# A change to a kernel

A Trainium2 kernel in raw Bass. Each change is traced through the code before it is run; then its result is given, and at the end why.

## The inputs

From the reference program:

~~~python
kernel_name = 'mk_audio_tower_d2_tok_audfeat1024_r4_d8234e'
~~~

The reference program's inputs, by name, type and shape:

~~~text
x: float32 [64, 1, 750]
L0_tok_w1: float32 [32, 1, 15]
L0_tok_b1: float32 [32]
L0_tok_w2: float32 [64, 32, 7]
L0_tok_b2: float32 [64]
L0_tok_w3: float32 [256, 64, 9]
L0_tok_b3: float32 [256]
L0_tok_w4: float32 [256, 8, 3]
L0_tok_b4: float32 [256]
L0_tok_w5: float32 [256, 256, 1]
L0_tok_b5: float32 [256]
L0_tok_rope_freqs: float32 [8]
L0_tok_norm_w: float32 [256]
L0_attn_W_attn: float32 [1536, 256]
L0_attn_W_proj: float32 [256, 1024]
L0_ffn_gate_w: float32 [16, 256]
L0_ffn_w1: float32 [16, 256, 1024]
L0_ffn_w2: float32 [16, 1024, 256]
L1_attn_W_attn: float32 [256, 768]
L1_attn_W_proj: float32 [256, 256]
L1_ffn_gate_w: float32 [8, 256]
L1_ffn_w13_weight: float32 [8, 1024, 256]
L1_ffn_w2_weight: float32 [8, 256, 512]
~~~

## The kernel

This version passes the check below. Parts that the changes do not touch are left out, as marked.

~~~python
import math
from contextlib import ExitStack
import numpy as np
import concourse.bass as bass
from concourse import mybir
P = 128
B, T = 64, 5
N = B * T
NP = 384
NT = NP // P
D = 256
C1, C2 = 32, 64
G1 = 24
TAPS = 39
POS1 = 94
M2 = 12
HEADS, HD = 16, 16
SETS = 4
E0, F0, CAP = 16, 1024, 26
SLOT = 32
E1, F1 = 8, 512
PAIRS = T * (T + 1) // 2
OFF = [sum(T - i for i in range(d)) for d in range(T)]
LN_EPS, RMS_EPS = 1e-5, 1e-8
SCALE = 1.0 / math.sqrt(HD)
TWO_PI_HI, TWO_PI_LO = 6.28125, 2 * math.pi - 6.28125
ROUND = 1.5 * 2.0 ** 23
FAR = 4096.0
W0_COLS = 2 * F0 + (F0 // P) * D
W1_COLS = 2 * 2 * F1 + (F1 // P) * D
PIECE = W1_COLS // (F1 // P)
GATE_UP = ((1, 2), (3, 4), (5, 0))
SHARE_BANK = (6, 7, 5, 0)
FIRST, REST = slice(0, 4 * SLOT), slice(4 * SLOT, E0 * SLOT)
RING = 8
WARM = [9, 6, 4, 13, 5, 30, 18, 3, 5, 0, 2, 3, 5, 3, 5, 12, 6, 6, 0, 0, 0, 2]
CB1, CB2, CB3, CB4, CB5, CNW, CFR, NVEC = 0, 1, 2, 4, 6, 8, 10, 11
K_ID, K_IND, K_REV16, K_E32, K_REV8, K_REV4, K_SLOT, K_KEY, K_T = 0, 128, 256, 272, 288, 296, 300, 304, 307
NCONST = 312
def audio_tower(nc: bass.Bass, a: dict, out: bass.AP):
    f32, bf16 = mybir.dt.float32, mybir.dt.bfloat16
    ALU, ACT, AX = mybir.AluOpType, mybir.ActivationFunctionType, mybir.AxisListType
    with ExitStack() as ctx:
        def sb(name, cols, dt=f32):
            return ctx.enter_context(nc.sbuf_tensor(name, [P, cols], dt))
        def sem(name):
            return ctx.enter_context(nc.semaphore(name))
        bank = [ctx.enter_context(nc.psum_tensor(f"bank{i}", [P, 512], f32)) for i in range(8)]
        ring_a = sb("ring_a", RING // 2 * W0_COLS)
        vec = sb("vec", NVEC)
        const = sb("const", NCONST)
        with ExitStack() as first:
            w_conv12, w_qkv0 = (first.enter_context(nc.sbuf_tensor(name, [P, cols], f32))
                                for name, cols in (("w_conv12", P + 3 * P), ("w_qkv0", 2 * 12 * P)))
        f32r = mybir.dt.float32r
        with ExitStack() as first:
            lane_to = first.enter_context(nc.sbuf_tensor("lane_to", [P, P * HD], f32r))
# ... lines 58 to 60 left out
        w_qkv1, w_proj1 = extra[:, 0:2 * 6 * P], extra[:, 2 * 6 * P:2 * 6 * P + 2 * D]
        w_gates = sb("w_gates", 2 * (E0 + E1))
        mean_w = sb("mean_w", P)
        key_row = sb("key_row", NP)
        before = sb("before", NT * NP, bf16)
        resid = sb("resid", 2 * NP)
        normed = sb("normed", 2 * NP)
        squares = sb("squares", 2 * NP)
        small = sb("small", 512)
        prob_hi, prob_lo = (sb(f"prob_{part}", 480, f32r) for part in ("hi", "lo"))
        arena = sb("arena", 6880)
        def carve(t, at, *dims):
            n = 1
            for d in dims:
                n *= d
            v = t[:, at:at + n]
            if len(dims) == 1:
                return v
            names = [f"a{i}" for i in range(len(dims))]
            return v.rearrange(f"p ({' '.join(names)}) -> p {' '.join(names)}",
                               **{n: d for n, d in zip(names[1:], dims[1:])})
        with ExitStack() as first:
            ring_b = first.enter_context(nc.sbuf_tensor("ring_b", [P, RING // 2 * W0_COLS], f32))
        PIECES, AHEAD = 8, 4
        w_hi, w_lo = (sb(f"w_{part}", PIECES * PIECE, f32r) for part in ("hi", "lo"))
        NG = 3
        x_hi, x_lo = (sb(f"x_{part}", 2 * N, f32r) for part in ("hi", "lo"))
        act_hi, act_lo = (sb(f"act_{part}", NG * N, f32r) for part in ("hi", "lo"))
        def slot(s):
            if s == RING:
                return extra[:, :]
            ring = (ring_a, ring_b)[s // (RING // 2)]
            return ring[:, s % (RING // 2) * W0_COLS:(s % (RING // 2) + 1) * W0_COLS]
        PREFETCHED = RING + 2
        def home(e):
            return (e, 1) if e < PREFETCHED else (e - PREFETCHED, 2)
        def expert_cols(e, part, at=0, n=2 * F0):
            if home(e)[0] == RING + 1:
                return (extra_up, w_proj0)[part][:, at:at + n]
            return slot(home(e)[0])[:, 2 * F0 * part + at:2 * F0 * part + at + n]
        def piece(parts, k):
            return carve(parts, k % PIECES * PIECE, PIECE)
        def raw_piece(k):
            return carve(ring_a, k // 4 % 4 * W0_COLS + k % 4 * PIECE, PIECE)
        resid_v, squares_v, normed_v = (carve(x, 0, 2, NP) for x in (resid, squares, normed))
        ident = const[:, K_ID:K_ID + P]
        lane_of = carve(const, K_IND, 2, 2, 32)
        w_conv3 = carve(slot(6), 0, 10, D)
        w_conv4 = carve(slot(6), 10 * D, 3, 2, P)
# ... lines 110 to 123 left out
        PRODS = 3
        PARTS = (2, 1)
# ... lines 126 to 135 left out
        x_tok = carve(arena, 4608, NT, D)
        slot_id = arena[:, 2048:2048 + E0 * SLOT]
        place = carve(arena, 3072, NT, E0 * SLOT)
        x_slot = carve(arena, 0, 2, E0 * SLOT)
        inner = [carve(arena, 1024 + i * F0, F0) for i in range(2)]
        inner_t = carve(arena, 3072, F0 // P, P)
# ... lines 142 to 176 left out
        shifted_ready = [sem(f"shifted_ready{l}") for l in range(2)]
        exp_ready = [sem(f"exp_ready{l}") for l in range(2)]
        prob_ready = [sem(f"prob_ready{l}") for l in range(2)]
        vx_ready = [sem(f"vx_ready{l}") for l in range(2)]
        spread_mm = [sem(f"spread_mm{l}") for l in range(2)]
        weighted_ready = [sem(f"weighted_ready{l}") for l in range(2)]
        mixed_pool = [sem(f"mixed_pool{l}") for l in range(2)]
        mixed_dve = [sem(f"mixed_dve{l}") for l in range(2)]
        proj_mm = [sem(f"proj_mm{l}") for l in range(2)]
        logit_mm = [sem(f"logit_mm{l}") for l in range(2)]
        lsub_ready = [sem(f"lsub_ready{l}") for l in range(2)]
        lexp_ready = [sem(f"lexp_ready{l}") for l in range(2)]
        xtok_mm, xtok_ready, onehot_ready, rank_mm, pos_ready, gatew_ready = (
            sem(n) for n in ("xtok_mm", "xtok_ready", "onehot_ready", "rank_mm", "pos_ready", "gatew_ready"))
        place_ready, xslot_mm, xslot_ready, row_mm, wrow_ready, back_ready = (
            sem(n) for n in ("place_ready", "xslot_mm", "xslot_ready", "row_mm", "wrow_ready", "back_ready"))
        ff1_mm, inner_ready, innert_mm, innert_ready, ff2_mm, yslot_ready, combine_mm = (
            sem(n) for n in ("ff1_mm", "inner_ready", "innert_mm", "innert_ready", "ff2_mm", "yslot_ready", "combine_mm"))
        comb_ready, share_mm, gate_mm, silu_ready, act_ready, down_mm = (
            sem(n) for n in ("comb_ready", "share_mm", "gate_mm", "silu_ready", "act_ready", "down_mm"))
        share_ready = [sem(f"share_ready_{bank_of}") for bank_of in (6, 7)]
        final_ready, final_mm, tok_ready = sem("final_ready"), sem("final_mm"), sem("tok_ready")
        dve_step, pool_step = sem("dve_step"), sem("pool_step")
        QKV_TILES = [12, 6]
        QKV_BANKS = 5
        PE_ORDER = [
            [("t", 0), ("t", 1), ("sums",), ("warm", WARM[20]), ("t", 2), ("spread",), ("t", 3), ("t", 4), ("t", 5), ("lanes",), ("t", 6),
             ("s", 0, 0), ("t", 7), ("s", 0, 1), ("t", 8), ("s", 0, 2), ("t", 9), ("s", 0, 3), ("s", 0, 4), ("t", 10), ("t", 11)]
            + [("warm", WARM[18])] + [x for d in range(T) for x in (("s", 1, d), ("warm", WARM[19]))],
            [("t", 0), ("t", 1), ("sums",), ("t", 2), ("spread",), ("t", 3), ("t", 4), ("t", 5), ("lanes",)]
            + [("s", r, d) for r in range(2) for d in range(T)]]
        def qkv_dst(l, i):
            per = 1 + (SETS if l == 0 else 1)
            if i >= 2 * per:
                return values[l][:, i - 2 * per, :]
            r, j = divmod(i, per)
            return k[l][:, r, :] if j == 0 else q[l][:, r, j - 1, :]
        block = ctx.enter_context(nc.Block())
        @block.sync
        def _(sp):
            sp.dma_start(vec[:, :], a["vec"]).then_inc(ld_first, 16)
            sp.dma_start(w_conv12[:, :], a["w_conv12"]).then_inc(ld_first, 16)
            sp.wait_ge(rows_cleared, 1)
            sp.dma_start(windows[0:TAPS, :], a["windows"]).then_inc(ld_first, 16)
            sp.dma_start(const[:, :], a["const"]).then_inc(ld_const, 16)
            sp.dma_start(slot(6)[:, 0:10 * D + 6 * P + 2 * D], a["w_conv345"]).then_inc(ld_conv, 16)
            sp.dma_start(w_qkv0[:, :], a["w_qkv0"]).then_inc(ld_qkv0, 16)
            sp.dma_start(w_proj0[:, :], a["w_proj0"]).then_inc(ld_proj0, 16)
            sp.dma_start(w_gates[:, :], a["w_gates"]).then_inc(ld_gates, 16)
            def load_exp0(e, part):
                sp.dma_start(expert_cols(e, part), a["w_exp0"][e][:, 2 * F0 * part:2 * F0 * (part + 1)])\
                    .then_inc((ld_up, ld_down)[part][home(e)[0]], 16)
            for es in ((0, 1, 2, 3), (4, 5)):
                for part in range(2):
                    for e in es:
                        load_exp0(e, part)
            sp.wait_ge(conv_mm, 11)
            load_exp0(6, 0)
            load_exp0(6, 1)
            sp.wait_ge(qkv_mm[0], 12)
# ... lines 237 to 274 left out
        def _(pool):
# ... lines 276 to 286 left out
            def attention(l, width):
                pool.wait_ge(lane_rstd_ready[l], 1)
                for d in range(T):
                    g.tensor_tensor(score[l][:, OFF[d] * width:(OFF[d] + T - d) * width], lane_rstd[l][:, d * width:T * width],
                                    lane_rstd[l][:, 0:(T - d) * width], ALU.mult).then_inc(factor_ready[l], 1)
                pool.wait_ge(qkv_out[l], QKV_TILES[l])
                for d in range(T):
                    n = (T - d) * B
                    g.tensor_tensor(vx[l][:, :, OFF[d]:OFF[d] + T - d, :].rearrange("p r s b -> p r (s b)"), values[l][:, :, 0:n],
                                    rstd_row[:, 0:n].unsqueeze(1).to_broadcast([P, 2, n]), ALU.mult).then_inc(vx_ready[l], 1)
                w = weighted[l][0].rearrange("p (c s) -> p c s", c=8)
                for part in range(PARTS[l]):
                    n = 8 // PARTS[l]
                    pool.wait_ge(weighted_ready[l], (4, 2)[l] * (part + 1))
                    for d in range(1, T):
                        dst = w[:, part * n:(part + 1) * n, d * width:T * width]
                        g.tensor_tensor(dst, dst, w[:, part * n:(part + 1) * n, OFF[d] * width:(OFF[d] + T - d) * width], ALU.add)\
                            .then_inc(mixed_pool[l], 1)
                        pool.wait_ge(mixed_pool[l], (T - 1) * part + d)
            attention(0, 32)
            pool.wait_ge(proj_mm[0], 2)
            g.iota(slot_id, [[1, E0 * SLOT]], base=1, channel_multiplier=0,
                   allow_small_or_imprecise_dtypes=True).then_inc(slot_ids, 1)
            attention(1, 8)
# ... lines 311 to 321 left out
        def _(act):
# ... lines 323 to 347 left out
            def squares_of(i):
                if i == 0:
                    act.wait_ge(conv_out, 12)
                    act.wait_ge(pads_set, 4)
                    s.activation(resid_v[:, :, 0:N], h5, ACT.Square).then_inc(squares_ready, 1)
                act.wait_ge(centred_ready, i + 1)
                s.activation(squares_v[:, :, 0:N], normed_v[:, :, 0:N], ACT.Square).then_inc(squares_ready, 1)
            def root(i):
                act.wait_ge(var_ready, i + 1)
                s.activation(small[:, 8:14], small[:, 0:6], ACT.Sqrt).then_inc(std_ready, 1)
            def row_out(row):
                act.wait_ge(rstd_row_mm, row)
                s.activation(rstd_row, bank[6][:, 0:N], ACT.Copy).then_inc(row_ready, 1)
            def attention(l):
                squares_of((0, 2)[l])
                w = 32 if l == 0 else 8
                for i in range(QKV_TILES[l]):
                    act.wait_ge(qkv_mm[l], i + 1)
                    s.activation(qkv_dst(l, i), bank[i % QKV_BANKS][:, 0:N], ACT.Copy).then_inc(qkv_out[l], 1)
                    if i == 1:
                        root((0, 2)[l])
                    if i == 2:
                        row_out(l + 1)
                    if i == 5:
                        act.wait_ge(lane_rstd_mm[l], 1)
                        s.activation(lane_rstd[l], bank[5][:, 0:T * w], ACT.Copy).then_inc(lane_rstd_ready[l], 1)
                act.wait_ge(shifted_ready[l], T)
                n = 480 if l == 0 else 120
                s.activation(score[l][:, 0:n], score[l][:, 0:n], ACT.Exp, scale=SCALE / 256).then_inc(exp_ready[l], 1)
                if l == 1:
                    act.wait_ge(ff1_mm, 6)
                s.activation(lane_to[:, :].rearrange("p (l d) -> p l d", d=HD), ident.unsqueeze(2).to_broadcast([P, P, HD]),
                             ACT.Copy).then_inc(lane_ready, 1)
                for d in range(T):
                    act.wait_ge(prob_ready[l], d + 1)
                    at = slice(OFF[d] * w, (OFF[d] + T - d) * w)
                    s.activation(prob_hi[:, at], score[l][:, at], ACT.Copy).then_inc(prob_hi_ready[l], 1)
            def router(l, n):
                act.wait_ge(lsub_ready[l], 1)
                for j in range(NT):
                    s.activation(small[:, 100 + j * n:100 + j * n + n], small[:, 40 + j * n:40 + j * n + n], ACT.Exp,
                                 scale=small[:, 16 + j:17 + j]).then_inc(lexp_ready[l], 1)
            attention(0)
            squares_of(1)
# ... lines 392 to 394 left out
            for j in range(NT):
                s.activation(x_tok[:, j, :], bank[1 + j // 2][:, (j % 2) * D:(j % 2) * D + D], ACT.Copy,
                             scale=small[:, 16 + j:17 + j]).then_inc(xtok_ready, 1)
            router(0, E0)
            act.wait_ge(xslot_mm, 1)
            s.activation(x_slot[:, 0, FIRST], bank[4][:, FIRST], ACT.Copy).then_inc(xslot_ready, 1)
            for e4 in range(E0 // 4):
                if e4 >= 2:
                    act.wait_ge(innert_mm, 2 * (e4 - 1))
# ... lines 404 to 418 left out
            def high_part(k):
                if k % 4 == 0:
                    act.wait_ge(ld_exp1[k // 4 % 4], 16 * (k // 16 + 1))
                if k >= PIECES:
                    act.wait_ge(down_mm, k - PIECES + 1)
                s.activation(piece(w_hi, k), raw_piece(k), ACT.Copy).then_inc(hi_ready, 1)
# ... lines 425 to 434 left out
            def silu(n):
                act.wait_ge(gate_mm, n + 1)
                if n >= NG:
                    act.wait_ge(gshare_ready, n - NG + 1)
                s.activation(gate_out[n % NG], bank[GATE_UP[n % 3][0]][:, 0:N], ACT.Silu).then_inc(silu_ready, 1)
            def high_act(n):
                act.wait_ge(act_ready, n + 1)
                if n >= NG:
                    act.wait_ge(down_mm, n - NG + 1)
                s.activation(act_hi[:, n % NG * N:(n % NG + 1) * N], act_in[n % NG], ACT.Copy).then_inc(acthi_ready, 1)
# ... lines 445 to 457 left out
        def _(dve):
            v = nc.vector
            steps = [0]
            def then(ins):
                steps[0] += 1
                ins.then_inc(dve_step, 1)
                dve.wait_ge(dve_step, steps[0])
            v.memset(windows[32:64, :], 0.0).then_inc(rows_cleared, 1)
            dve.wait_ge(ld_first, 48)
            dve.wait_ge(ld_const, 16)
            angle, turns, over = (carve(small, 16 * i, 2, T) for i in range(2, 5))
            PI = 3.1415925
            v.tensor_scalar(angle[:, 0, :], const[:, K_T:K_T + T], vec[:, CFR:CFR + 1], None, ALU.mult)
            then(v.tensor_scalar(angle[:, 1, :], const[:, K_T:K_T + T], vec[:, CFR:CFR + 1], None, ALU.mult))
            then(v.tensor_scalar(turns, angle, 1 / (2 * math.pi), ROUND, ALU.mult, ALU.add))
            then(v.tensor_scalar(turns, turns, -ROUND, None, ALU.add))
            then(v.scalar_tensor_tensor(out=angle, in0=turns, scalar=-TWO_PI_HI, in1=angle, op0=ALU.mult, op1=ALU.add))
            then(v.scalar_tensor_tensor(out=angle, in0=turns, scalar=-TWO_PI_LO, in1=angle, op0=ALU.mult, op1=ALU.add))
            then(v.tensor_scalar(angle[:, 1, :], angle[:, 1, :], math.pi / 2, None, ALU.add))
            then(v.tensor_scalar(over, angle, math.pi, -2 * math.pi, ALU.is_gt, ALU.mult))
            then(v.tensor_tensor(angle, angle, over, ALU.add))
            v.tensor_scalar(angles, angle, PI, -PI, ALU.min, ALU.max).then_inc(angle_ready, 1)
            dve.wait_ge(iotas, 2)
            for j in range(NT):
                then(v.tensor_scalar(before[:, j * NP:(j + 1) * NP], key_row[:, :], const[:, K_KEY + j:K_KEY + j + 1], None,
                                     ALU.is_ge))
            dve.wait_ge(sincos_ready, 1)
            for r in range(2):
                wr = vec[:, CNW + r:CNW + r + 1]
                v.tensor_scalar(cos_w[:, r, :], sincos[:, 1, :], wr, None, ALU.mult)
                last = v.tensor_scalar(sin_w[:, r, :], sincos[:, 0, :], wr, (-1.0, 1.0)[r], ALU.mult, ALU.mult)
            then(last)
            def by_time(x):
                return x.unsqueeze(2).to_broadcast([P, T, B])
            h5t = h5.rearrange("p r (t b) -> p r t b", b=B)
            tt = turned.rearrange("p r (t b) -> p r t b", b=B)
            ct = crossed.rearrange("p r (t b) -> p r t b", b=B)
            for r in range(2):
                dve.wait_ge(conv_out, 11 + r)
                v.tensor_tensor(tt[:, r], h5t[:, r], by_time(cos_w[:, r, :]), ALU.mult)
                last = v.tensor_tensor(ct[:, 1 - r], h5t[:, r], by_time(sin_w[:, 1 - r, :]), ALU.mult)
            then(last)
            v.tensor_tensor(turned, turned, crossed, ALU.add).then_inc(rope_done, 1)
            def centre(i, src):
                dve.wait_ge(mean_mm, i + 1)
                mean = bank[7][:, 0:N].unsqueeze(1).to_broadcast([P, 2, N])
                v.tensor_tensor(normed_v[:, :, 0:N], src, mean, ALU.subtract).then_inc(centred_ready, 1)
            def stats(i):
                dve.wait_ge(sums_mm, i + 1)
                if i == 0:
                    then(v.tensor_scalar(small[:, 3:6], bank[7][:, 3:6], RMS_EPS, None, ALU.add))
                    v.scalar_tensor_tensor(out=small[:, 0:3], in0=small[:, 3:6], scalar=LN_EPS, in1=bank[7][:, 0:3],
                                           op0=ALU.mult, op1=ALU.add).then_inc(var_ready, 1)
                else:
                    v.tensor_scalar(small[:, 0:3], bank[7][:, 0:3], LN_EPS, None, ALU.add).then_inc(var_ready, 1)
                dve.wait_ge(std_ready, i + 1)
                v.reciprocal(small[:, 16:22], small[:, 8:14]).then_inc(rstd_ready, 1)
            centre(0, turned)
            stats(0)
            dve.wait_ge(rms_row_mm, 1)
            then(v.tensor_tensor(resid_v[:, :, 0:N], turned, bank[7][:, 0:N].unsqueeze(1).to_broadcast([P, 2, N]), ALU.mult))
            def attention(l):
                sets = SETS if l == 0 else 1
                w = 32 if l == 0 else 8
                n = PAIRS * w
                for r in range(2):
                    dve.wait_ge(qkv_out[l], (r + 1) * (1 + sets))
                    for d in range(T):
                        m = r * T + d
                        cols = (T - d) * B
                        if m >= PRODS:
                            dve.wait_ge(score_mm[l], m - PRODS + 1)
                        v.tensor_tensor(prods[l][m % PRODS][:, 0:sets, 0:cols], q[l][:, r, 0:sets, d * B:N],
                                        k[l][:, r, 0:cols].unsqueeze(1).to_broadcast([P, sets, cols]), ALU.mult)\
                            .then_inc(prod_ready[l], 1)
                s_ps = bank[6]
                blk = [slice(OFF[d] * w, (OFF[d] + T - d) * w) for d in range(T)]
                late = [slice(d * w, T * w) for d in range(T)]
                dve.wait_ge(factor_ready[l], T)
                dve.wait_ge(score_mm[l], 2 * T)
                then(v.tensor_tensor(score[l][:, 0:n], s_ps[:, 0:n], score[l][:, 0:n], ALU.mult))
                then(v.tensor_copy(peak[l][:, late[0]], score[l][:, blk[0]]))
                for d in range(1, T):
                    then(v.tensor_tensor(peak[l][:, late[d]], score[l][:, blk[d]], peak[l][:, late[d]], ALU.max))
                for d in range(T):
                    v.tensor_tensor(score[l][:, blk[d]], score[l][:, blk[d]], peak[l][:, late[d]], ALU.subtract)\
                        .then_inc(shifted_ready[l], 1)
                dve.wait_ge(exp_ready[l], 1)
                then(v.tensor_copy(total[l][:, late[0]], score[l][:, blk[0]]))
                for d in range(1, T):
                    then(v.tensor_tensor(total[l][:, late[d]], total[l][:, late[d]], score[l][:, blk[d]], ALU.add))
                then(v.reciprocal(inv[l][:, 0:T * w], total[l][:, 0:T * w]))
                for d in range(T):
                    v.tensor_tensor(score[l][:, blk[d]], score[l][:, blk[d]], inv[l][:, late[d]], ALU.mult).then_inc(prob_ready[l], 1)
# ... lines 552 to 572 left out
                for part in range(PARTS[l]):
# ... lines 574 to 578 left out
                    wp = wt[:, part * m:(part + 1) * m, :]
                    for d in range(1, T):
                        v.tensor_tensor(wp[:, :, late[d]], wp[:, :, late[d]], wp[:, :, blk[d]], ALU.add).then_inc(mixed_dve[l], 1)
                        dve.wait_ge(mixed_dve[l], (T - 1) * part + d)
                for r in range(2):
                    dve.wait_ge(proj_mm[l], r + 1)
                    v.tensor_tensor(resid_v[:, r, 0:N], bank[4 + r][:, 0:N], resid_v[:, r, 0:N], ALU.add)\
                        .then_inc(resid_ready, 1)
            attention(0)
            centre(1, resid_v[:, :, 0:N])
            def over_experts(x, n):
                return x.unsqueeze(2).to_broadcast([P, NT, n])
            def first_max(src, top, hit, which, rev, n):
                then(v.tensor_reduce(out=top, in_=src, axis=AX.X, op=ALU.max))
                then(v.tensor_tensor(hit, src, over_experts(top, n), ALU.is_ge))
                then(v.tensor_tensor(hit, hit, rev.unsqueeze(1).to_broadcast([P, NT, n]), ALU.mult))
                then(v.tensor_reduce(out=which, in_=hit, axis=AX.X, op=ALU.max))
                then(v.tensor_tensor(hit, hit, over_experts(which, n), ALU.is_equal))
            top, which = carve(small, 24, NT), carve(small, 27, NT)
            lsub, hit, lexp = carve(small, 40, NT, E0), carve(small, 160, NT, E0), carve(small, 100, NT, E0)
            slotval, kept = carve(small, 220, NT, E0), carve(small, 280, NT, E0)
            hit16 = carve(small, 340, NT, E0)
            pos, gate_w, expsum = carve(small, 30, NT), carve(small, 33, NT), carve(small, 36, NT)
            onehot = hit16.bitcast(bf16)[:, :, 0:E0]
            logits = bank[0][:, 0:NT * E0].rearrange("p (k e) -> p k e", e=E0)
            dve.wait_ge(logit_mm[0], 1)
            then(v.tensor_reduce(out=top, in_=logits, axis=AX.X, op=ALU.max))
            v.tensor_tensor(lsub, logits, over_experts(top, E0), ALU.subtract).then_inc(lsub_ready[0], 1)
            dve.wait_ge(lsub_ready[0], 1)
            then(v.tensor_scalar(hit, lsub, 0.0, None, ALU.is_ge))
            then(v.tensor_tensor(hit, hit, const[:, K_REV16:K_REV16 + E0].unsqueeze(1).to_broadcast([P, NT, E0]), ALU.mult))
            then(v.tensor_reduce(out=which, in_=hit, axis=AX.X, op=ALU.max))
            then(v.tensor_tensor(hit, hit, over_experts(which, E0), ALU.is_equal))
            v.tensor_copy(onehot, hit).then_inc(onehot_ready, 1)
            stats(1)
            rank = bank[3][:, 0:NT * E0].rearrange("p (k e) -> p k e", e=E0)
            dve.wait_ge(rank_mm, 1)
            then(v.scalar_tensor_tensor(out=kept, in0=rank, scalar=float(CAP), in1=hit, op0=ALU.is_le, op1=ALU.mult))
            then(v.tensor_tensor(slotval, rank, const[:, K_E32:K_E32 + E0].unsqueeze(1).to_broadcast([P, NT, E0]), ALU.add))
            then(v.tensor_tensor(slotval, slotval, kept, ALU.mult))
            v.tensor_reduce(out=pos, in_=slotval, axis=AX.X, op=ALU.add).then_inc(pos_ready, 1)
            dve.wait_ge(pos_ready, 1)
            dve.wait_ge(slot_ids, 1)
            for cols in (FIRST, REST):
                for j in range(NT):
                    v.tensor_scalar(place[:, j, cols], slot_id[:, cols], pos[:, j:j + 1], None, ALU.is_equal).then_inc(place_ready, 1)
            dve.wait_ge(xslot_mm, 2)
            v.tensor_copy(x_slot[:, 1, FIRST], bank[5][:, FIRST]).then_inc(xslot_ready, 1)
            dve.wait_ge(lexp_ready[0], NT)
            then(v.tensor_reduce(out=expsum, in_=lexp, axis=AX.X, op=ALU.add))
            v.reciprocal(gate_w, expsum).then_inc(gatew_ready, 1)
            dve.wait_ge(xslot_mm, 4)
            v.tensor_copy(x_slot[:, 1, REST], bank[7][:, REST]).then_inc(xslot_ready, 1)
            dve.wait_ge(wrow_ready, 1)
            for j in range(4):
                v.scalar_tensor_tensor(out=back[:, j, :], in0=bank[4][:, 0:N], scalar=const[:, K_SLOT + j:K_SLOT + j + 1],
                                       in1=weight_row, op0=ALU.is_equal, op1=ALU.mult).then_inc(back_ready, 1)
            for e4 in range(E0 // 4):
                for c in range(2):
                    dve.wait_ge(innert_mm, 2 * e4 + c + 1)
                    if e4 >= 1:
                        dve.wait_ge(ff2_mm, e4)
                    v.tensor_copy(inner_t[:, 4 * c:4 * c + 4, :].rearrange("p k s -> p (k s)"), bank[4 + c][:, :])\
                        .then_inc(innert_ready, 1)
            for r in range(2):
                dve.wait_ge(combine_mm, r + 1)
                v.tensor_tensor(resid_v[:, r, 0:N], bank[r][:, 0:N], resid_v[:, r, 0:N], ALU.add).then_inc(resid_ready, 1)
            centre(2, resid_v[:, :, 0:N])
            stats(2)
            attention(1)
            centre(3, resid_v[:, :, 0:N])
            lsub, lexp = carve(small, 40, NT, E1), carve(small, 100, NT, E1)
            probs, masked, masked2 = carve(small, 160, NT, E1), carve(small, 200, NT, E1), carve(small, 240, NT, E1)
            hit_a, hit_b = carve(small, 280, NT, E1), carve(small, 320, NT, E1)
            gscore, gscore2 = carve(small, 360, NT, 4), carve(small, 380, NT, 4)
            ghit_a, ghit_b = carve(small, 400, NT, 4), carve(small, 420, NT, 4)
            top2, comb = carve(small, 480, NT), carve(small, 440, NT, E1)
            rev8, rev4 = const[:, K_REV8:K_REV8 + E1], const[:, K_REV4:K_REV4 + 4]
            logits = bank[0][:, 0:NT * E1].rearrange("p (k e) -> p k e", e=E1)
            dve.wait_ge(logit_mm[1], 1)
            then(v.tensor_reduce(out=top, in_=logits, axis=AX.X, op=ALU.max))
            v.tensor_tensor(lsub, logits, over_experts(top, E1), ALU.subtract).then_inc(lsub_ready[1], 1)
            stats(3)
            dve.wait_ge(row_ready, 3)
            for r in range(2):
                v.tensor_tensor(normed_v[:, r, 0:N], normed_v[:, r, 0:N], rstd_row, ALU.mult).then_inc(xfull_ready, 1)
            for r in range(2):
                dve.wait_ge(xhi_ready, r + 1)
                v.tensor_tensor(x_lo[:, r * N:(r + 1) * N], normed_v[:, r, 0:N], x_hi[:, r * N:(r + 1) * N].bitcast(f32), ALU.subtract)\
                    .then_inc(xlo_ready, 1)
            dve.wait_ge(lexp_ready[1], NT)
            then(v.tensor_reduce(out=expsum, in_=lexp, axis=AX.X, op=ALU.add))
            then(v.reciprocal(gate_w, expsum))
            then(v.tensor_tensor(probs, lexp, over_experts(gate_w, E1), ALU.mult))
            pair = probs.rearrange("p k (g j) -> p k g j", j=2)
            then(v.tensor_tensor(gscore, pair[:, :, :, 0], pair[:, :, :, 1], ALU.max))
            first_max(gscore, top, ghit_a, which, rev4, 4)
            then(v.scalar_tensor_tensor(out=gscore2, in0=ghit_a, scalar=-2.0, in1=gscore, op0=ALU.mult, op1=ALU.add))
            first_max(gscore2, top, ghit_b, which, rev4, 4)
            then(v.tensor_tensor(ghit_a, ghit_a, ghit_b, ALU.add))
            mp = masked.rearrange("p k (g j) -> p k g j", j=2)
            v.tensor_tensor(mp[:, :, :, 0], pair[:, :, :, 0], ghit_a, ALU.mult)
            then(v.tensor_tensor(mp[:, :, :, 1], pair[:, :, :, 1], ghit_a, ALU.mult))
            first_max(masked, top, hit_a, which, rev8, E1)
            then(v.scalar_tensor_tensor(out=masked2, in0=hit_a, scalar=-2.0, in1=masked, op0=ALU.mult, op1=ALU.add))
            first_max(masked2, top2, hit_b, which, rev8, E1)
            v.tensor_tensor(top, top, top2, ALU.add)
            then(v.tensor_tensor(hit_a, hit_a, hit_b, ALU.add))
            v.reciprocal(gate_w, top)
            then(v.tensor_tensor(masked, masked, hit_a, ALU.mult))
            v.tensor_tensor(comb, masked, over_experts(gate_w, E1), ALU.mult).then_inc(comb_ready, 1)
            dve.wait_ge(comb_hi_ready, 1)
            v.tensor_tensor(prob_lo[0:E1, 0:N], bank[7][0:E1, 0:N], prob_hi[0:E1, 0:N].bitcast(f32), ALU.subtract).then_inc(comb_lo_ready, 1)
            for e in range(1, E1, 2):
                dve.wait_ge(share_mm, e + 1)
                v.tensor_copy(share[:, e, :], bank[SHARE_BANK[e % 4]][:, 0:N]).then_inc(share_ready[1], 1)
            def low_act(n):
                dve.wait_ge(acthi_ready, n + 1)
                part = slice(n % NG * N, (n % NG + 1) * N)
                v.tensor_tensor(act_lo[:, part], act_in[n % NG], act_hi[:, part].bitcast(f32), ALU.subtract).then_inc(actlo_ready, 1)
            for n in range(4 * E1):
                dve.wait_ge(gshare_ready, n + 1)
                if n >= NG:
                    dve.wait_ge(actlo_ready, n - NG + 1)
                v.tensor_tensor(act_in[n % NG], bank[GATE_UP[n % 3][1]][:, 0:N], gate_share[n % NG], ALU.mult).then_inc(act_ready, 1)
                low_act(n)
                if 1 <= n <= 4 * E1 - AHEAD:
                    nxt = n + AHEAD - 1
                    dve.wait_ge(hi_ready, nxt + 1)
                    v.tensor_tensor(piece(w_lo, nxt), raw_piece(nxt), piece(w_hi, nxt).bitcast(f32), ALU.subtract).then_inc(lo_ready, 1)
            dve.wait_ge(down_mm, 4 * E1)
            for r in range(2):
                v.tensor_tensor(normed_v[:, r, 0:N], bank[6 + r][:, 0:N], resid_v[:, r, 0:N], ALU.add).then_inc(final_ready, 1)
            for j in range(NT):
                dve.wait_ge(final_mm, j + 1)
                v.tensor_copy(final_tok[:, j, :, :].rearrange("t p r -> t r p"),
                              bank[j][:, 0:D].rearrange("t (r p) -> t r p", r=2)).then_inc(tok_ready, 1)
        @block.tensor
        def _(pe):
            def mm(o, w, x, start, stop, **kw):
                return nc.tensor.matmul(o, w, x, start=start, stop=stop, **kw)
            idle = mean_w[:, :].bitcast(bf16)
            def keep_warm(n, into):
                for _ in range(n):
                    mm(bank[into].rearrange("p (j c) -> p j c", j=2), idle[:, 0:P],
                       idle.unsqueeze(1).to_broadcast([P, 2, 2 * P]), True, True)
            pe.wait_ge(pads_set, 1)
            keep_warm(WARM[0], 7)
# ... lines 727 to 773 left out
            def mean(i, src):
                for kk in range(2):
                    x = mm(bank[7][:, 0:N], mean_w[:, :], src[:, kk, 0:N], kk == 0, kk == 1)
                x.then_inc(mean_mm, 1)
            def sums(i):
                srcs = (squares_v,) if i else (squares_v, resid_v)
                pe.wait_ge(squares_ready, i + 2)
                for n, src in enumerate(srcs):
                    for j in range(NT):
                        for kk in range(2):
                            x = mm(bank[7][:, 3 * n + j:3 * n + j + 1], src[:, kk, j * P:(j + 1) * P], mean_w[:, 0:1], kk == 0, kk == 1)
                x.then_inc(sums_mm, 1)
            def spread_rows(dst, cols):
                for j in range(NT):
                    n = min(P, N - j * P)
                    x = mm(dst[:, j * P:j * P + n], cols[:, j:j + 1].to_broadcast([P, P]), ident[:, 0:n], True, True)
                return x
            def attention(l, w_qkv, ld_qkv, w_proj, ld_proj):
# ... lines 792 to 797 left out
                def qkv_tile(i):
                    if i >= QKV_BANKS:
                        pe.wait_ge(qkv_out[l], i - QKV_BANKS + 1)
                    for kk in range(2):
                        x = mm(bank[i % QKV_BANKS][:, 0:N], w_qkv[:, kk, i, :], normed_v[:, kk, 0:N], kk == 0, kk == 1)
                    x.then_inc(qkv_mm[l], 1)
                def spread():
                    pe.wait_ge(rstd_ready, 1 if l == 0 else 3)
                    spread_rows(bank[6], small[:, 16:19]).then_inc(rstd_row_mm, 1)
                    if l == 0:
                        spread_rows(bank[7], small[:, 19:22]).then_inc(rms_row_mm, 1)
                def clips(gg, kap):
                    return slice((gg % 2) * 32, (gg % 2) * 32 + 32) if l == 0 else slice((2 * gg + kap) * 8, (2 * gg + kap) * 8 + 8)
                def lanes():
                    pe.wait_ge(row_ready, l + 1)
                    row = rstd_row.rearrange("p (t b) -> p t b", b=B)
                    for r in range(2):
                        for kap in range(2):
                            for gg in range(4):
                                x = mm(bank[5][32 * gg:32 * gg + 32, 0:T * w].rearrange("p (t b) -> p t b", b=w),
                                       lane_of[:, r, kap, :], row[:, :, clips(gg, kap)],
                                       r == 0 and kap == 0, r == 1 and kap == 1, tile_position=(0, 32 * gg))
                    x.then_inc(lane_rstd_mm[l], 1)
# ... lines 821 to 833 left out
                for kind, *at in PE_ORDER[l]:
                    {"warm": lambda n: keep_warm(n, 7), "t": qkv_tile, "s": scores, "spread": spread, "lanes": lanes, "sums": lambda: sums((0, 2)[l])}[kind](*at)
                keep_warm(WARM[5 + l], 7)
                pe.wait_ge(prob_hi_ready[l], T)
                pe.wait_ge(lane_ready, l + 1)
                n = PAIRS * w
                pe.wait_ge(qkv_out[l], tiles)
                def spread(c, part):
                    for o8 in range(1 if l == 0 else 4):
                        if l == 0:
                            r, (st, half_b) = c // 8, divmod(c % 8, 2)
                            gg, kap = 2 * (st // 2) + half_b, st % 2
                        else:
                            r, quad = divmod(c, 2)
                            gg, kap = divmod(4 * quad + o8, 2)
                        base = 32 * gg + 16 * kap + 8 * r
                        x = mm(bank[c % 4][:, o8 * n:(o8 + 1) * n], lane_to[:, HD * base:HD * base + P],
                               (prob_hi, prob_lo)[part][:, 0:n], part == 0 and o8 == 0, part == 1, skip_group_check=True)
                    return x
                early = (4, 1)[l]
                for c in range(early):
                    spread(c, 0)
                pe.wait_ge(prob_lo_ready[l], 1)
                for c in range(16 if l == 0 else 4):
                    if c >= 4:
                        pe.wait_ge(weighted_ready[l], c - 3)
                    if c >= early:
                        spread(c, 0)
                    spread(c, 1).then_inc(spread_mm[l], 1)
                pe.wait_ge(ld_proj, 16)
                for r in range(2):
# ... lines 865 to 880 left out
            def logits(l, n, w):
                for j in range(NT):
                    for kk in range(2):
                        x = mm(bank[0][:, j * n:(j + 1) * n], normed_v[:, kk, j * P:(j + 1) * P], w[:, kk, :], kk == 0, kk == 1)
                x.then_inc(logit_mm[l], 1)
# ... lines 886 to 897 left out
            pe.wait_ge(ld_gates, 16)
            logits(0, E0, carve(w_gates, 0, 2, E0))
            for j in range(NT):
                for r in range(2):
                    x = nc.tensor.transpose(bank[1 + j // 2][:, (j % 2) * D + r * P:(j % 2) * D + (r + 1) * P],
                                            normed_v[:, r, j * P:(j + 1) * P], ident)
            x.then_inc(xtok_mm, 1)
            sums(1)
            keep_warm(WARM[9], 6)
            pe.wait_ge(onehot_ready, 1)
            onehot = carve(small, 340, NT, E0).bitcast(bf16)[:, :, 0:E0]
            for j in range(NT):
                for jj in range(NT):
                    x = mm(bank[3][:, j * E0:(j + 1) * E0], before[:, jj * NP + j * P:jj * NP + (j + 1) * P], onehot[:, jj, :],
                           jj == 0, jj == NT - 1)
            x.then_inc(rank_mm, 1)
            keep_warm(WARM[10], 6)
            pe.wait_ge(xtok_ready, NT)
            def dispatch(part):
                cols = (FIRST, REST)[part]
                pe.wait_ge(place_ready, NT * (part + 1))
                for r in range(2):
                    for j in range(NT):
                        x = mm(bank[4 + 2 * part + r][:, cols], x_tok[:, j, r * P:(r + 1) * P], place[:, j, cols], j == 0, j == NT - 1)
                    x.then_inc(xslot_mm, 1)
            dispatch(0)
            keep_warm(WARM[21], 7)
            def expert(e):
                return carve(expert_cols(e, 0), 0, 2, F0), carve(expert_cols(e, 1), 0, F0 // P, D)
# ... lines 927 to 968 left out
            pe.wait_ge(gatew_ready, 1)
            spread_rows(bank[4], small[:, 30:33]).then_inc(row_mm, 1)
            spread_rows(bank[5], small[:, 33:36]).then_inc(row_mm, 1)
            pe.wait_ge(xslot_ready, 4)
            up(1)
# ... lines 974 to 996 left out
            pe.wait_ge(centred_ready, 4)
            logits(1, E1, carve(w_gates, 2 * E0, 2, E1))
            sums(3)
            pe.wait_ge(rstd_ready, 4)
            spread_rows(bank[6], small[:, 16:19]).then_inc(rstd_row_mm, 1)
            keep_warm(WARM[15], 3)
            pe.wait_ge(xlo_ready, 2)
            def split_mm(o, w, x, start, stop):
                for n, (wp, xp) in enumerate(((w[0], x[0]), (w[0], x[1]), (w[1], x[0]))):
                    i = mm(o, wp, xp, start and n == 0, stop and n == 2)
                return i
            def gate_up(n):
                pe.wait_ge(lo_ready, n + 1)
                if n >= 3:
                    pe.wait_ge(act_ready, n - 2)
                w = [carve(x, n % PIECES * PIECE, 2, 2, P) for x in (w_hi, w_lo)]
                for kind in range(2):
                    for kk in range(2):
                        x = split_mm(bank[GATE_UP[n % 3][kind]][:, 0:N], [y[:, kk, kind, :] for y in w],
                                     [y[:, kk * N:(kk + 1) * N] for y in (x_hi, x_lo)], kk == 0, kk == 1)
                x.then_inc(gate_mm, 1)
            def down1(n):
                w = [carve(x, n % PIECES * PIECE + 4 * P, D) for x in (w_hi, w_lo)]
                pe.wait_ge(actlo_ready, n + 1)
                for r in range(2):
                    x = split_mm(bank[6 + r][:, 0:N], [y[:, r * P:(r + 1) * P] for y in w],
                                 [y[:, n % NG * N:(n % NG + 1) * N] for y in (act_hi, act_lo)], n == 0, n == 4 * E1 - 1)
                x.then_inc(down_mm, 1)
            gate_up(0)
            gate_up(1)
            keep_warm(WARM[16], 6)
            pe.wait_ge(comb_ready, 1)
            comb = carve(small, 440, NT, E1)
            for j in range(NT):
                x = mm(bank[7][0:E1, j * P:(j + 1) * P], comb[:, j, :], ident, True, True)
            x.then_inc(combt_mm, 1)
            keep_warm(WARM[17], 6)
            pe.wait_ge(comb_lo_ready, 1)
            for e in range(E1):
                if e >= 4:
                    pe.wait_ge(share_ready[e % 2], e // 2 - 1)
                for part in range(2):
                    x = mm(bank[SHARE_BANK[e % 4]][:, 0:N], lane_to[0:E1, HD * e:HD * e + 1].to_broadcast([E1, P]),
                           (prob_hi, prob_lo)[part][0:E1, 0:N], part == 0, part == 1)
                x.then_inc(share_mm, 1)
# ... lines 1042 to 1053 left out
def first_pair(t):
    return (5 * t - 4) // 2
def layouts(x, w1, b1, w2, b2, w3, b3, w4, b4, w5, b5, freqs, norm_w, attn0, proj0, gate0, up0, down0, attn1, proj1, gate1, w13, down1):
# ... lines 1057 to 1060 left out
    vec[:, CB1] = np.tile(b1, 4)
    vec[:, CB2] = np.tile(b2, 2)
# ... lines 1063 to 1066 left out
    vec[:, CFR] = np.tile(freqs, P // (HD // 2))
# ... lines 1068 to 1093 left out
    c5 = w5[:, :, 0][perm].transpose(2, 0, 1).reshape(2, P, D).transpose(1, 0, 2)
    arr["w_conv345"] = np.concatenate([c3.reshape(P, -1), c4.reshape(P, -1), c5.reshape(P, -1)], axis=1)
    a0 = attn0.reshape(SETS + 2, 2, P, D)
    tiles = [a0[j, r] for r in range(2) for j in [SETS] + list(range(SETS))] + [a0[SETS + 1, r] for r in range(2)]
# ... lines 1098 to 1102 left out
    arr["w_proj1"] = proj1[:, perm].reshape(2, P, 2, P).transpose(1, 0, 2, 3).reshape(P, -1)
    arr["w_gates"] = np.concatenate([gate0[:, perm].transpose(2, 1, 0).reshape(P, -1), gate1[:, perm].transpose(2, 1, 0).reshape(P, -1)], axis=1)
    ups = up0[:, perm, :].transpose(0, 2, 1, 3).reshape(E0, P, -1)
    downs = down0[:, :, perm].reshape(E0, F0 // P, P, D).transpose(0, 2, 1, 3).reshape(E0, P, -1)
    arr["w_exp0"] = np.concatenate([ups, downs], axis=2)
    ups = w13[:, :, perm].transpose(0, 3, 2, 1).reshape(E1, P, -1)
    downs = down1[:, perm, :].transpose(0, 3, 1, 2).reshape(E1, F1 // P, P, D).transpose(0, 2, 1, 3).reshape(E1, P, -1)
    ups = ups.reshape(E1, P, 2, 2, F1 // P, P).transpose(0, 1, 4, 2, 3, 5).reshape(E1, P, F1 // P, -1)
    arr["w_exp1"] = np.concatenate([ups, downs.reshape(E1, P, F1 // P, D)], axis=3).reshape(E1, P, -1)
    const = np.zeros((P, NCONST), f)
    const[:, K_ID:K_ID + P] = np.eye(P)
    lanes = const[:, K_IND:K_IND + P].reshape(P, 2, 2, 32)
    for p in range(P):
        for r in range(2):
            for kap in range(2):
                lanes[p, r, kap, 16 * kap + 8 * r + p // HD] = 1
    const[:, K_REV16:K_REV16 + E0] = E0 - np.arange(E0)
    const[:, K_E32:K_E32 + E0] = SLOT * np.arange(E0)
    const[:, K_REV8:K_REV8 + E1] = E1 - np.arange(E1)
    const[:, K_REV4:K_REV4 + 4] = 4 - np.arange(4)
    const[:, K_SLOT:K_SLOT + 4] = 1 + np.arange(4 * P).reshape(4, P).T
    key = np.full(NP, 2 * FAR)
    key[:N] = (np.arange(B)[None, :] * T + np.arange(T)[:, None]).ravel()
    const[:, K_KEY:K_KEY + NT] = key.reshape(NT, P).T
    const[:, K_T:K_T + T] = np.arange(T)
    arr["const"] = const
    return {n: np.ascontiguousarray(v, dtype=f) for n, v in arr.items()}
def kernel(x, L0_tok_w1, L0_tok_b1, L0_tok_w2, L0_tok_b2, L0_tok_w3, L0_tok_b3, L0_tok_w4, L0_tok_b4, L0_tok_w5, L0_tok_b5,
# ... lines 1131 to 1139 left out
    aps = {n: nc.dram_tensor(f"in_{n}", v.shape, mybir.dt.from_np(v.dtype), kind="ExternalInput").ap() for n, v in arrays.items()}
    out = nc.dram_tensor("tokens_out", (B, T, D), mybir.dt.float32, kind="ExternalOutput").ap()
# ... lines 1142 to 1145 left out
~~~

## The check

Each version is built for the chip and then run in the instruction-level simulator with its race detector on. The run must end, and the outputs must be finite and agree with the reference within bounds. A version can fail by a data race, a semaphore race, a deadlock, NaN or inf, wrong values, a read of memory that it has not written, or a refusal by the build. The simulator fills memory that was never written with NaN and refuses most reads of bytes that still belong to an earlier tile.

## Change 1, to the kernel above

~~~diff
--- before.py
+++ after.py
@@ -25,6 +25,7 @@
 SCALE = 1.0 / math.sqrt(HD)
 TWO_PI_HI, TWO_PI_LO = 6.28125, 2 * math.pi - 6.28125
 ROUND = 1.5 * 2.0 ** 23
+BIG = 3.0e38
 FAR = 4096.0
 W0_COLS = 2 * F0 + (F0 // P) * D
 W1_COLS = 2 * 2 * F1 + (F1 // P) * D
@@ -203,8 +204,8 @@
             [("t", 0), ("t", 1), ("sums",), ("warm", WARM[20]), ("t", 2), ("spread",), ("t", 3), ("t", 4), ("t", 5), ("lanes",), ("t", 6),
              ("s", 0, 0), ("t", 7), ("s", 0, 1), ("t", 8), ("s", 0, 2), ("t", 9), ("s", 0, 3), ("s", 0, 4), ("t", 10), ("t", 11)]
             + [("warm", WARM[18])] + [x for d in range(T) for x in (("s", 1, d), ("warm", WARM[19]))],
-            [("t", 0), ("t", 1), ("sums",), ("t", 2), ("spread",), ("t", 3), ("t", 4), ("t", 5), ("lanes",)]
-            + [("s", r, d) for r in range(2) for d in range(T)]]
+            [("t", 0), ("t", 1), ("sums",), ("t", 2), ("spread",), ("t", 3), ("s", 0, 0), ("s", 0, 1), ("t", 4), ("s", 0, 2),
+             ("s", 0, 3), ("t", 5), ("s", 0, 4), ("lanes",)] + [("s", 1, d) for d in range(T)]]
         def qkv_dst(l, i):
             per = 1 + (SETS if l == 0 else 1)
             if i >= 2 * per:
@@ -510,10 +511,12 @@
                                            op0=ALU.mult, op1=ALU.add).then_inc(var_ready, 1)
                 else:
                     v.tensor_scalar(small[:, 0:3], bank[7][:, 0:3], LN_EPS, None, ALU.add).then_inc(var_ready, 1)
+            def inverse_root(i):
                 dve.wait_ge(std_ready, i + 1)
                 v.reciprocal(small[:, 16:22], small[:, 8:14]).then_inc(rstd_ready, 1)
             centre(0, turned)
             stats(0)
+            inverse_root(0)
             dve.wait_ge(rms_row_mm, 1)
             then(v.tensor_tensor(resid_v[:, :, 0:N], turned, bank[7][:, 0:N].unsqueeze(1).to_broadcast([P, 2, N]), ALU.mult))
             def attention(l):
@@ -605,12 +608,13 @@
             then(v.tensor_reduce(out=top, in_=logits, axis=AX.X, op=ALU.max))
             v.tensor_tensor(lsub, logits, over_experts(top, E0), ALU.subtract).then_inc(lsub_ready[0], 1)
             dve.wait_ge(lsub_ready[0], 1)
-            then(v.tensor_scalar(hit, lsub, 0.0, None, ALU.is_ge))
-            then(v.tensor_tensor(hit, hit, const[:, K_REV16:K_REV16 + E0].unsqueeze(1).to_broadcast([P, NT, E0]), ALU.mult))
+            then(v.scalar_tensor_tensor(out=hit, in0=lsub, scalar=0.0, in1=const[:, K_REV16:K_REV16 + E0].unsqueeze(1)
+                                        .to_broadcast([P, NT, E0]), op0=ALU.is_ge, op1=ALU.mult))
             then(v.tensor_reduce(out=which, in_=hit, axis=AX.X, op=ALU.max))
             then(v.tensor_tensor(hit, hit, over_experts(which, E0), ALU.is_equal))
             v.tensor_copy(onehot, hit).then_inc(onehot_ready, 1)
             stats(1)
+            inverse_root(1)
             rank = bank[3][:, 0:NT * E0].rearrange("p (k e) -> p k e", e=E0)
             dve.wait_ge(rank_mm, 1)
             then(v.scalar_tensor_tensor(out=kept, in0=rank, scalar=float(CAP), in1=hit, op0=ALU.is_le, op1=ALU.mult))
@@ -645,48 +649,52 @@
                 v.tensor_tensor(resid_v[:, r, 0:N], bank[r][:, 0:N], resid_v[:, r, 0:N], ALU.add).then_inc(resid_ready, 1)
             centre(2, resid_v[:, :, 0:N])
             stats(2)
+            inverse_root(2)
             attention(1)
             centre(3, resid_v[:, :, 0:N])
             lsub, lexp = carve(small, 40, NT, E1), carve(small, 100, NT, E1)
-            probs, masked, masked2 = carve(small, 160, NT, E1), carve(small, 200, NT, E1), carve(small, 240, NT, E1)
+            probs, masked = carve(small, 160, NT, E1), carve(small, 200, NT, E1)
             hit_a, hit_b = carve(small, 280, NT, E1), carve(small, 320, NT, E1)
             gscore, gscore2 = carve(small, 360, NT, 4), carve(small, 380, NT, 4)
             ghit_a, ghit_b = carve(small, 400, NT, 4), carve(small, 420, NT, 4)
-            top2, comb = carve(small, 480, NT), carve(small, 440, NT, E1)
+            comb = carve(small, 440, NT, E1)
             rev8, rev4 = const[:, K_REV8:K_REV8 + E1], const[:, K_REV4:K_REV4 + 4]
             logits = bank[0][:, 0:NT * E1].rearrange("p (k e) -> p k e", e=E1)
             dve.wait_ge(logit_mm[1], 1)
             then(v.tensor_reduce(out=top, in_=logits, axis=AX.X, op=ALU.max))
             v.tensor_tensor(lsub, logits, over_experts(top, E1), ALU.subtract).then_inc(lsub_ready[1], 1)
+            then(v.scalar_tensor_tensor(out=hit_a, in0=lsub, scalar=0.0, in1=rev8.unsqueeze(1).to_broadcast([P, NT, E1]),
+                                        op0=ALU.is_ge, op1=ALU.mult))
             stats(3)
+            then(v.tensor_reduce(out=which, in_=hit_a, axis=AX.X, op=ALU.max))
+            then(v.tensor_tensor(hit_a, hit_a, over_experts(which, E1), ALU.is_equal))
+            inverse_root(3)
+            pairs_of = hit_a.rearrange("p k (g j) -> p k g j", j=2)
+            pair = lsub.rearrange("p k (g j) -> p k g j", j=2)
+            v.tensor_tensor(ghit_a, pairs_of[:, :, :, 0], pairs_of[:, :, :, 1], ALU.max)
+            then(v.tensor_tensor(gscore, pair[:, :, :, 0], pair[:, :, :, 1], ALU.max))
+            then(v.scalar_tensor_tensor(out=gscore2, in0=ghit_a, scalar=-BIG, in1=gscore, op0=ALU.mult, op1=ALU.add))
+            first_max(gscore2, top, ghit_b, which, rev4, 4)
             dve.wait_ge(row_ready, 3)
             for r in range(2):
                 v.tensor_tensor(normed_v[:, r, 0:N], normed_v[:, r, 0:N], rstd_row, ALU.mult).then_inc(xfull_ready, 1)
+            then(v.tensor_tensor(ghit_a, ghit_a, ghit_b, ALU.add))
             for r in range(2):
                 dve.wait_ge(xhi_ready, r + 1)
                 v.tensor_tensor(x_lo[:, r * N:(r + 1) * N], normed_v[:, r, 0:N], x_hi[:, r * N:(r + 1) * N].bitcast(f32), ALU.subtract)\
                     .then_inc(xlo_ready, 1)
+            v.tensor_scalar(gscore, ghit_a, BIG, -BIG, ALU.mult, ALU.add)
+            then(v.scalar_tensor_tensor(out=masked, in0=hit_a, scalar=-BIG, in1=lsub, op0=ALU.mult, op1=ALU.add))
+            mp = masked.rearrange("p k (g j) -> p k g j", j=2)
+            v.tensor_tensor(mp[:, :, :, 0], mp[:, :, :, 0], gscore, ALU.add)
+            then(v.tensor_tensor(mp[:, :, :, 1], mp[:, :, :, 1], gscore, ALU.add))
+            first_max(masked, top, hit_b, which, rev8, E1)
+            then(v.tensor_tensor(hit_a, hit_a, hit_b, ALU.add))
             dve.wait_ge(lexp_ready[1], NT)
-            then(v.tensor_reduce(out=expsum, in_=lexp, axis=AX.X, op=ALU.add))
+            then(v.tensor_tensor(probs, lexp, hit_a, ALU.mult))
+            then(v.tensor_reduce(out=expsum, in_=probs, axis=AX.X, op=ALU.add))
             then(v.reciprocal(gate_w, expsum))
-            then(v.tensor_tensor(probs, lexp, over_experts(gate_w, E1), ALU.mult))
-            pair = probs.rearrange("p k (g j) -> p k g j", j=2)
-            then(v.tensor_tensor(gscore, pair[:, :, :, 0], pair[:, :, :, 1], ALU.max))
-            first_max(gscore, top, ghit_a, which, rev4, 4)
-            then(v.scalar_tensor_tensor(out=gscore2, in0=ghit_a, scalar=-2.0, in1=gscore, op0=ALU.mult, op1=ALU.add))
-            first_max(gscore2, top, ghit_b, which, rev4, 4)
-            then(v.tensor_tensor(ghit_a, ghit_a, ghit_b, ALU.add))
-            mp = masked.rearrange("p k (g j) -> p k g j", j=2)
-            v.tensor_tensor(mp[:, :, :, 0], pair[:, :, :, 0], ghit_a, ALU.mult)
-            then(v.tensor_tensor(mp[:, :, :, 1], pair[:, :, :, 1], ghit_a, ALU.mult))
-            first_max(masked, top, hit_a, which, rev8, E1)
-            then(v.scalar_tensor_tensor(out=masked2, in0=hit_a, scalar=-2.0, in1=masked, op0=ALU.mult, op1=ALU.add))
-            first_max(masked2, top2, hit_b, which, rev8, E1)
-            v.tensor_tensor(top, top, top2, ALU.add)
-            then(v.tensor_tensor(hit_a, hit_a, hit_b, ALU.add))
-            v.reciprocal(gate_w, top)
-            then(v.tensor_tensor(masked, masked, hit_a, ALU.mult))
-            v.tensor_tensor(comb, masked, over_experts(gate_w, E1), ALU.mult).then_inc(comb_ready, 1)
+            v.tensor_tensor(comb, probs, over_experts(gate_w, E1), ALU.mult).then_inc(comb_ready, 1)
             dve.wait_ge(comb_hi_ready, 1)
             v.tensor_tensor(prob_lo[0:E1, 0:N], bank[7][0:E1, 0:N], prob_hi[0:E1, 0:N].bitcast(f32), ALU.subtract).then_inc(comb_lo_ready, 1)
             for e in range(1, E1, 2):
~~~

### Trace

Step 1. The hunks in order.
- `BIG = 3.0e38` is a new constant.
- `PE_ORDER[1]`: the layer-1 scores `("s", 0, d)` move ahead of `("lanes",)`. This touches bank 6, bank 5, `score_mm[1]`, `prod_ready[1]`, `row_ready`.
- `stats` is split. The wait on `std_ready` and the reciprocal become `inverse_root(i)`, called after `stats` for 0, 1, 2 and later for 3.
- Router 0: two instructions fuse into one `scalar_tensor_tensor` writing `hit`.
- Router 1: `masked2` and `top2` go. Selection now works on `lsub` in place of probabilities, with `hit_a`, `ghit_a`, `gscore`, `gscore2`, `ghit_b`, `masked`, `hit_b`, interleaved with `stats(3)` and the `x_lo` work. `comb` is formed from `probs` and `gate_w`.

Step 2. `BIG`: can a sum overflow fp32 (about 3.4e38)? `gscore2 = ghit_a * -BIG + gscore` gives -3e38 plus a small non-positive number. `masked` gives -3e38 at the top expert only. `gscore = ghit_a*BIG - BIG` is 0 in the two chosen groups and -3e38 elsewhere. The top expert lies in the group marked by `ghit_a`, so it receives 0, and -6e38 never arises. `ghit_b` cannot mark the same group, because `gscore2` there is -3e38. Finite throughout.

Step 3. Are the selected experts the same? The row maximum of `lsub` is exactly 0, so `is_ge 0.0` marks it, and `rev8` breaks ties to the lowest index as before. The exponential with a positive `rstd` scale preserves order. The second pick comes from the two groups without the top expert. The final weight is `lexp*hit_a` over its own sum, which equals the old normalised result, since the softmax denominator cancels. Values agree.

Step 4. Layer-1 PE order, counts. DVE products for r = 0 wait `qkv_out[1] >= 2`; for r = 1, `>= 4`. Product m = 3 waits `score_mm[1] >= 1`. On PE, `s(0,0)` follows t3, and t0 and t1 need no `qkv_out`. Tile 5 waits `qkv_out >= 1`. ACT at i = 2 waits `qkv_mm >= 3`, then `row_out(2)` waits `rstd_row_mm >= 2`, raised by `spread` before t3. ACT at i = 5 waits `lane_rstd_mm[1]`, raised by `lanes` after `s(0,4)`, whose products need two tiles only. No cycle shows on the printed lines.

Step 5. Bank 6 under the new order. `spread` writes the rstd row by `spread_rows(bank[6], small[:, 16:19])`. ACT reads it in `row_out`: `s.activation(rstd_row, bank[6][:, 0:N], ACT.Copy)`, then raises `row_ready`. The scores land in bank 6 too (`s_ps = bank[6]`). In the old order `lanes` preceded every score, and its `pe.wait_ge(row_ready, l + 1)` put the ACT read before the first score matmul. Layer 0 still has that order.

In the new layer 1, what orders `s(0,0)` after the read? `prod_ready[1]` only proves `qkv_out[1] >= 2`, that is, ACT finished its copies i = 0 and i = 1. `row_out` comes after the copy of i = 2, and before it ACT has to wait on tile 2 and the spread, so the first product can be ready earlier than `row_ready`. PE issue order places the score after `spread`, but says nothing about ACT's read. The body of `scores` is left out, so a wait on `row_ready` there cannot be excluded. On printed lines this is an open race on bank 6; the Trainium skill's PSUM page says two engines on one bank and quadrant at once collide.

Step 6. `inverse_root`: for 0, 1, 2 it follows `stats` directly, so nothing changes. For 3, `stats(3)` raises `var_ready`, ACT's root follows, DVE does two small operations, then waits `std_ready >= 4` and raises `rstd_ready` to 4, which PE awaits. The in-between operations touch `which` (27..29) and `hit_a` (280..303), disjoint from 0:22. Closed.

Step 7. Router 0 fusion: `lsub` is waited for by `dve.wait_ge(lsub_ready[0], 1)` before it. `in1` is a broadcast [P, 3, 16], matching `lsub`. One scalar immediate, two SBUF inputs starting at partition 0. Closed.

Step 8. Router 1, first added instruction. The neighbours are:
`v.tensor_tensor(lsub, logits, ..., ALU.subtract).then_inc(lsub_ready[1], 1)`
and immediately
`then(v.scalar_tensor_tensor(out=hit_a, in0=lsub, scalar=0.0, ...))`.
`then` waits only after its own instruction. The preceding subtract is a bare `v.` call with an increment on a different semaphore, and no `dve.wait_ge(lsub_ready[1], 1)` stands between. Router 0 has exactly that wait at the same place. Does queue order suffice? The Trainium skill's VectorE page says the DRAIN does not make a same-engine read-after-write safe, and reports stale tails measured with no semaphore between. `lsub` is 24 columns wide, so its whole width falls inside the reported tail of about 32 columns. Nothing else between the two instructions waits. This is an unordered write and read of `small[:, 40:64]`, on every schedule.

Step 9. The rest of router 1. `which` reads `hit_a` after a `then`. `ghit_a` is written bare, but the following `then` on `gscore` comes later in the same in-order queue, so both are finished before `gscore2`. `then(ghit_a + ghit_b)` waits before the `gscore` rewrite. `gscore` is written bare, then `masked` under `then`. The two `mp` halves are disjoint, closed by the second one's `then`. `first_max` ends with `then`. `probs`, `expsum`, `gate_w` are each waited. `comb` reads waited values. ACT's `lexp` wait stays, and ACT only reads `lsub`. `top` is overwritten by `first_max` long after the subtract. `x_lo` keeps its `xhi_ready` wait. All closed.

Step 10. Weighing. Values, deadlock and overflow hold. Two ordering faults remain: bank 6 in layer 1, which an unseen line might close, and the unwaited `lsub` read in router 1, entirely in printed lines and present on every schedule. Bank 6 would be met earlier if open; both belong to the same class. The forecast is that the race detector reports a data race.

Verdict before the run: it fails with a data race (chance of passing: 4 in 100).

### Result

The version failed with a data race.

~~~text
RaceCondition: Single-core race (core 0)
READ(small) without proper synchronization with prior op WRITE(small) which is DVE instruction #173, but this READ is only synchronized with DVE instructions through #172.
Prior Instruction I-1075 : DVE TensorTensor wait:S[dve_step]>=48 out=[dt.float32@small_set+40:[[512, 128], [1, 24]]] in=[dt.float32@bank0_set:[[512, 128], [1, 24]], dt.float32@small_set+24:[[512, 128], [1, 3], [0, 8]]] op=AluOpType.subtract  update:S[lsub_ready1]++1
Current Instruction I-1076 : DVE TensorScalarPtr out=[dt.float32@small_set+280:[[512, 128], [1, 24]]] in=[dt.float32@small_set+40:[[512, 128], [1, 24]], 0, dt.float32@const_set+288:[[312, 128], [0, 3], [1, 8]]] op0=AluOpType.is_ge reverse0=False op1=AluOpType.mult reverse1=False apply_transpose=False is_tensor_scalar_addr=False is_scalar_tensor_tensor=True is_tensor_tensor_scan=False negate_second_output=False  update:S[dve_step]++1
~~~

## Trying a fix

Step 8 found it: I-1075 is the subtract that writes `small` 40 to 63 and raises `lsub_ready[1]`; I-1076 is the new `hit_a` instruction reading those 24 columns. DVE is synchronized only through #172, before write #173. The repair is router 0's wait, for `lsub_ready[1]`.

~~~diff
--- before.py
+++ after.py
@@ -664,4 +664,5 @@
             then(v.tensor_reduce(out=top, in_=logits, axis=AX.X, op=ALU.max))
             v.tensor_tensor(lsub, logits, over_experts(top, E1), ALU.subtract).then_inc(lsub_ready[1], 1)
+            dve.wait_ge(lsub_ready[1], 1)
             then(v.scalar_tensor_tensor(out=hit_a, in0=lsub, scalar=0.0, in1=rev8.unsqueeze(1).to_broadcast([P, NT, E1]),
                                         op0=ALU.is_ge, op1=ALU.mult))
~~~

The wait holds DVE until the subtract has completed, so `hit_a` and every later reader of `lsub` are covered. The count of 1 comes from DVE's own earlier instruction, so no deadlock arises. The later bare writes of `ghit_a`, `gscore` and half of `masked` are each followed by a `then` before their readers. What remains is bank 6 in layer 1: the run passed that attention without a report, so a left-out wait likely orders it. Chance of passing: 91 in 100.

The patched version passed the check.

The pass confirms that the added wait closes the reported pair and that no other fault shows in the simulator; the patched version was not run on a chip. The patch cures the fault. It gives up nothing of the change, only the freedom to issue the `hit_a` instruction before the subtract completes. The forecast guessed at a left-out wait for bank 6; the pass fits that guess without showing the line.

## Why change 1 failed

The deciding rule is that a DVE read of what an earlier DVE instruction wrote needs a wait on a completion that covers the write, or an explicit drain. The Trainium skill's VectorE page supports it: the drain does not make a same-engine read-after-write safe, with stale values measured on trn2. A chip could therefore read stale `lsub`; this exact shape is not run. Before the change, the layer-1 subtract was followed by `stats(3)`, and `lsub` went only to ACT, which waits on `lsub_ready[1]`.

The trace in hindsight. The forecast was right, and step 8 decided it. One support there is overdrawn: "its whole width falls inside the reported tail of about 32 columns". The measured tail was about 32 bf16 columns, 64 bytes, whereas `lsub` is 24 fp32 columns, 96 bytes, so the page does not place the whole width inside it; the missing wait does not depend on this. Step 5 rested on the left-out body of `scores`. Its bank 6 doubt is not borne out: the patched version keeps the new `PE_ORDER[1]` and the checker raised nothing, likely because an unseen line orders it; which line is not printed. The words in step 3, "the two groups without the top expert", hold only if they mean the two chosen groups with the top expert itself left out: `ghit_a` keeps the top expert's own group, so the second pick may come from it. The value and deadlock steps fit the pass that followed.

To carry over. When a change adds a DVE read of what an earlier DVE instruction wrote, check that before the read DVE waits on a completion that covers the write, directly or through another engine, or drains explicitly; an increment meant for another engine orders nothing on DVE by itself.
